# A change to a kernel

A Trainium2 kernel in Tile for eight cores. Each change is traced through the code before it is run; then its result is given, and at the end why.

## The kernel

This version passes the check below.

~~~python
import numpy as np
import concourse.bass as bass
import concourse.tile as tile
from concourse import mybir
from contextlib import ExitStack
F32 = mybir.dt.float32
BF16 = mybir.dt.bfloat16
U8 = mybir.dt.uint8
AF = mybir.ActivationFunctionType
ALU = mybir.AluOpType
AX = mybir.AxisListType
GROUPS = [list(range(8))]
PI = float(np.pi)
TH_MAX = 190.0
MAGIC = 12582912.0
NH = 256
def input_shard_spec():
    return {"L0_attn_x": (("core_a", "core_b"), "hbm", None)}
def run(*gens):
    gens = list(gens)
    while gens:
        for g in list(gens):
            try:
                next(g)
            except StopIteration:
                gens.remove(g)
def kernel(tc, ins, outs):
    with ExitStack() as st:
        _body(tc, ins, outs, st)
def _body(tc, ins, outs, st):
    nc = tc.nc
    out = outs[0]
    I = {k.replace("L0_attn_", "").replace("L0_ffn_", ""): v[tuple([slice(None)] * len(v.shape))] for k, v in ins.items()}
    cp = st.enter_context(tc.sbuf_pool(name="const", bufs=1))
    wp = st.enter_context(tc.sbuf_pool(name="wts", bufs=1))
    sp = st.enter_context(tc.sbuf_pool(name="act", bufs=1))
    hp = st.enter_context(tc.sbuf_pool(name="hid", bufs=4))
    pp = st.enter_context(tc.psum_pool(name="ps", bufs=2))
    ve, se, ge, te = nc.vector, nc.scalar, nc.gpsimd, nc.tensor
    PB = {"g": 2, "G": 1, "acc": 1, "h1": 2, "h2": 2}
    def ps(tag, name, shape=(128, 512), dt=F32):
        return pp.tile(list(shape), dt, tag=tag, name=name, bufs=PB[tag])
    def S(name, shape, dt=F32):
        return sp.tile(list(shape), dt, name=name)
    def C(name, shape, dt=F32):
        return cp.tile(list(shape), dt, name=name)
    ET = mybir.EngineType
    st.enter_context(tc.manual_schedule(engines={ET.PE, ET.Activation, ET.DVE, ET.Pool}))
    se.preload_act_table_set("silu_and_others")
    wrm = C("wrm", (128, 512), BF16)
    ve.memset(wrm[:], 1.0)
    def warm(n, tag):
        wps = ps(tag, "wps")
        for _ in range(n):
            te.matmul(wps[:], lhsT=wrm[:, 0:128], rhs=wrm[:], start=True, stop=True)
    warm(4, "g")
    pid = ve.partition_id()
    prev = ve.snap((pid // 2) * 2)
    pidv = ve.snap(pid)
    dma = nc.sync.dma_start
    x_sb = [S(f"x_sb{h}", (128, 2, 128), BF16) for h in range(2)]
    xview = I["x"][0].rearrange("(h p i) d -> h p i d", h=2, i=2)
    for h in range(2):
        dma(out=x_sb[h][:], in_=xview[h])
    rw_b = C("rw_b", (128, 8), BF16)
    dma(out=rw_b[:], in_=I["rw"])
    rb_b = C("rb_b", (128, 8), BF16)
    dma(out=rb_b[:], in_=I["rb"].partition_broadcast(128))
    ipw = I["in_proj_w"]
    cw_b = C("cw_b", (96, 3, 4), BF16)
    dma(out=cw_b[:], in_=I["conv_w"].rearrange("(j p) k -> p j k", p=96))
    wx = wp.tile([96, 3, 128], BF16, name="wx")
    dma(out=wx[:], in_=ipw[256:544, :].rearrange("(j p) d -> p j d", p=96))
    prm_b = C("prm_b", (128, 4), BF16)
    dma(out=prm_b[:, 0:1], in_=I["norm1_w"].unsqueeze(1))
    w1 = wp.tile([128, 9, 256], BF16, name="w1")
    w2 = wp.tile([128, 9, 256], BF16, name="w2")
    w3 = wp.tile([128, 9, 2, 128], BF16, name="w3")
    dma(out=w1[:, 0, :], in_=I["sw1"])
    dma(out=w2[:, 0, :], in_=I["sw2"])
    dma(out=w3[:, 0], in_=I["sw3"].rearrange("(j p) d -> p j d", p=128))
    def load_experts(a, b):
        dma(out=w1[:, 1 + a:1 + b, :], in_=I["ew1"][a:b].rearrange("e p h -> p e h"))
        dma(out=w2[:, 1 + a:1 + b, :], in_=I["ew2"][a:b].rearrange("e p h -> p e h"))
        dma(out=w3[:, 1 + a:1 + b].rearrange("p e j d -> p (e j) d"),
            in_=I["ew3"][a:b].rearrange("e (j p) d -> p (e j) d", p=128))
    load_experts(0, 2)
    load_experts(2, 5)
    load_experts(5, 8)
    cb = C("cb", (1, 288), BF16)
    dma(out=cb[:], in_=I["conv_b"].unsqueeze(0))
    wz = wp.tile([128, 2, 128], BF16, name="wz")
    dma(out=wz[:], in_=ipw[0:256, :].rearrange("(j p) d -> p j d", p=128))
    wd4 = C("wd4", (4, 129), BF16)
    dma(out=wd4[:, 0:128], in_=ipw[544:548, :])
    dma(out=wd4[:, 128:129], in_=I["dt_bias"].unsqueeze(1))
    al64 = C("al64", (64, 1), BF16)
    dma(out=al64[:], in_=I["A_log"].rearrange("h (n o) -> (h n) o", o=1))
    D_b = C("D_b", (128, 4), BF16)
    dma(out=D_b[:], in_=I["D"].partition_broadcast(128))
    dma(out=prm_b[:, 1:2], in_=I["norm2_w"].unsqueeze(1))
    gun = wp.tile([88, 2, 4, 128], BF16, name="gun")
    for q, nm in enumerate(("gate_w", "up_w")):
        dma(out=gun[:, q], in_=I[nm].rearrange("(j p) d -> p j d", p=88))
    dnn = wp.tile([128, 352], BF16, name="dnn")
    dma(out=dnn[:], in_=I["down_w"])
    won = wp.tile([128, 256], BF16, name="won")
    dma(out=won[:], in_=I["out_proj_w"])
    W = type("W", (), {})()
    ones = C("ones", (128, 128))
    ge.memset(ones[:], 1.0)
    mhalf = C("mhalf", (128, 8))
    ge.memset(mhalf[:], -0.5)
    phalf = C("phalf", (128, 8))
    ge.memset(phalf[:], 0.5)
    idf = C("idf", (128, 128))
    ge.affine_select(out=idf[:], in_=ones[:], compare_op=ALU.is_equal, fill=0.0, base=0,
                     pattern=[[-1, 128]], channel_multiplier=1)
    idb = C("idb", (128, 128), BF16)
    cmat = C("cmat", (128, 128))
    ge.tensor_scalar(out=cmat[:], in0=idf[:], scalar1=-1.0 / 128, scalar2=None, op0=ALU.add)
    rwf = C("rwf", (128, 8))
    rbf = C("rbf", (128, 8))
    def consts_a():
        W.hm = C("hm", (128, 4))
        ge.affine_select(out=W.hm[:], in_=ones[:, 0:4], compare_op=ALU.is_ge, fill=0.0, base=0,
                         pattern=[[-32, 4]], channel_multiplier=1)
        ge.affine_select(out=W.hm[:], in_=W.hm[:], compare_op=ALU.is_ge, fill=0.0, base=31,
                         pattern=[[32, 4]], channel_multiplier=-1)
        W.imr = C("imr", (128, 4))
        ge.affine_select(out=W.imr[:], in_=W.hm[:], compare_op=ALU.is_ge, fill=0.0, base=-16,
                         pattern=[[-32, 4]], channel_multiplier=1)
    def consts_b():
        zz = C("zz", (128, 64))
        ge.memset(zz[:], 0.0)
        zv = zz[:].rearrange("p (h n) -> p h n", h=4)
        W.Pm = C("Pm", (128, 4, 2, 16))
        ge.affine_select(out=W.Pm[:, :, 0, :], in_=zv, compare_op=ALU.not_equal, fill=1.0, base=-16,
                         pattern=[[-32, 4], [-1, 16]], channel_multiplier=1)
        ge.affine_select(out=W.Pm[:, :, 1, :], in_=zv, compare_op=ALU.not_equal, fill=-1.0, base=0,
                         pattern=[[-32, 4], [-1, 16]], channel_multiplier=1)
        W.Pb = C("Pb", (128, 128), BF16)
        W.Bm = C("Bm", (128, 4, 16))
        ge.affine_select(out=W.Bm[:], in_=zv, compare_op=ALU.not_equal, fill=1.0, base=-16,
                         pattern=[[-32, 4], [-1, 16]], channel_multiplier=1)
        ge.affine_select(out=W.Bm[:], in_=W.Bm[:], compare_op=ALU.not_equal, fill=1.0, base=0,
                         pattern=[[-32, 4], [-1, 16]], channel_multiplier=1)
        W.par = C("par", (128, 4, 2))
        ge.affine_select(out=W.par[:], in_=ones[:, 0:8].rearrange("p (a b) -> p a b", b=2), compare_op=ALU.not_equal,
                         fill=0.0, base=0, pattern=[[0, 4], [1, 2]], channel_multiplier=0)
        sel4f = C("sel4f", (4, 128))
        ge.affine_select(out=sel4f[:], in_=ones[0:4, :], compare_op=ALU.is_ge, fill=0.0, base=0,
                         pattern=[[1, 128]], channel_multiplier=-32)
        W.sel4 = C("sel4", (4, 128), BF16)
        ge.affine_select(out=W.sel4[:], in_=sel4f[:], compare_op=ALU.is_ge, fill=0.0, base=31,
                         pattern=[[-1, 128]], channel_multiplier=32)
        W.sel64 = C("sel64", (64, 4, 2, 16), BF16)
        W.one = C("oneN", (128, NH))
        W.hh = [S(f"hh{h}", (128, 2, 132)) for h in range(2)]
        W.LL = S("LL", (128, 513))
        W.X = S("X", (128, 513), BF16)
        W.onb = C("onb", (1, 128), BF16)
        W.sc = [S(f"sc{h}", (128, 2, 4, 4, 32), BF16) for h in range(2)]
    def consts_c():
        ge.memset(W.one[:], 1.0)
        ge.memset(W.LL[:, 0:1], 0.0)
        W.e11 = C("e11", (128, 1))
        ge.memset(W.e11[:], 1e-11)
        W.e5 = C("e5", (128, 1))
        ge.memset(W.e5[:], 1e-5)
        W.tiny = C("tiny", (128, 1))
        ge.memset(W.tiny[:], 1e-30)
        for h in range(2):
            ge.memset(W.hh[h][:, :, 128:129], float(np.sqrt(128e-6)))
        ge.memset(W.onb[:], 1.0)
        ge.tensor_copy(out=W.sel64[:], in_=idf[0:64, 0:64].rearrange("p (h o n) -> p h o n", h=4, o=1).to_broadcast([64, 4, 2, 16]))
    def consts_d():
        ve.tensor_copy(out=W.Pb[:], in_=W.Pm[:].rearrange("p h r n -> p (h r n)"))
        W.im1 = C("im1", (128, 1))
        ve.reduce_sum(out=W.im1[:], in_=W.imr[:], axis=AX.X)
        W.im4 = C("im4", (128, 1))
        ve.tensor_scalar(out=W.im4[:], in0=W.im1[:], scalar1=PI / 4, scalar2=None, op0=ALU.mult)
        ve.tensor_copy(out=W.X[:, 0:1], in_=W.im1[:])
        W.odd = C("odd", (128, 1))
        ve.tensor_copy(out=W.odd[:], in_=W.par[:].rearrange("p a b -> p (a b)")[:, bass.ds(pidv, 1)])
        W.hmo = C("hmo", (128, 4))
        ve.tensor_scalar(out=W.hmo[:], in0=W.hm[:], scalar1=W.odd[:], scalar2=None, op0=ALU.mult)
    def rpow(dst, src, tag, eps, mul=1.0):
        n = src.shape[-1]
        t = S(f"rp{tag}", (128, n))
        ve.tensor_scalar(out=t[:], in0=src, scalar1=mul, scalar2=eps, op0=ALU.mult, op1=ALU.add)
        ge.tensor_tensor(out=dst, in0=t[:], in1=mhalf[:, 0:n], op=ALU.pow)
    def stats(src, tag):
        mv = S(f"mv{tag}", (128, 2, 2))
        bs = S(f"bs{tag}", (128, 2, 6))
        for i in range(2):
            ve.bn_stats(out=bs[:, i, :], in_=src[:, i, :])
        for i in range(2):
            ve.bn_aggr(out=mv[:, i, :], in_=bs[:, i, :])
        return mv
    class Half:
        pass
    prw = ps("G", "prw", (128, 8))
    def front(src, tag, acc, pt="g", H=None):
        H = H or Half()
        H.acc, H.first = acc
        raw = src.dtype == F32
        pR = ps("g", "pR", (128, NH), F32 if raw else BF16)
        for i in range(2):
            te.transpose(pR[:, 128 * i:128 * i + 128], src[:, i, :], idf[:] if raw else idb[:])
        mv = stats(src, tag)
        rs = S(f"rs{tag}", (128, 2))
        rpow(rs[:], mv[:, :, 1], tag, 1e-5)
        yield H
        xTf = S(f"xTf{tag}", (128, NH))
        se.copy(out=xTf[:], in_=pR[:])
        yield
        pl = ps(pt, "pl", (128, 16))
        for i in range(2):
            te.matmul(pl[:, 8 * i:8 * i + 8], lhsT=xTf[:, 128 * i:128 * i + 128], rhs=W.rwc[:], start=True, stop=True)
        yield
        xn = S(f"xn{tag}", (128, 2, 128), BF16)
        for i in range(2):
            ve.tensor_scalar(out=xn[:, i, :], in0=src[:, i, :], scalar1=mv[:, i, 0:1],
                             scalar2=rs[:, i:i + 1], op0=ALU.subtract, op1=ALU.mult)
        yield
        lg = S(f"lg{tag}", (128, 2, 8))
        for i in range(2):
            ve.scalar_tensor_tensor(out=lg[:, i, :], in0=pl[:, 8 * i:8 * i + 8], scalar=rs[:, i:i + 1], in1=rbf[:], op0=ALU.mult, op1=ALU.add)
        pT = ps("g", "pT", (128, NH), BF16)
        for i in range(2):
            te.transpose(pT[:, 128 * i:128 * i + 128], xn[:, i, :], idb[:])
        yield
        m8 = S(f"m8{tag}", (128, 2, 8))
        ve.max(out=m8[:, 0, :], in_=lg[:, 0, :])
        H.xTb = S(f"xTb{tag}", (128, NH), BF16)
        ve.tensor_copy(out=H.xTb[:], in_=pT[:])
        ve.max(out=m8[:, 1, :], in_=lg[:, 1, :])
        nsm = S(f"sm{tag}", (128, 2, 1))
        ve.scalar_tensor_tensor(out=nsm[:], in0=m8[:, :, 0:1], scalar=-1.0, in1=m8[:, :, 1:2], op0=ALU.mult, op1=ALU.subtract)
        th = S(f"th{tag}", (128, 2, 8))
        mk = S(f"mk{tag}", (128, 2, 8))
        for i in range(2):
            ve.tensor_scalar(out=mk[:, i, :], in0=lg[:, i, :], scalar1=m8[:, i, 1:2], scalar2=0.5, op0=ALU.is_ge, op1=ALU.mult)
        yield
        for i in range(2):
            se.activation(out=th[:, i, :], in_=lg[:, i, :], func=AF.Tanh, scale=2.0, bias=nsm[:, i, :])
        H.gt = S(f"gt{tag}", (128, 2, 8), BF16)
        ve.scalar_tensor_tensor(out=H.gt[:], in0=th[:], scalar=1.0, in1=mk[:], op0=ALU.add, op1=ALU.mult)
        H.xg, H.s1, H.hb, H.p1 = {0: H.xTb}, {}, {}, {}
        yield
    def e_gate(H, e, eng=None):
        if e == 0:
            return
        G = ps("G", "G", (128, NH))
        for i in range(2):
            te.matmul(G[:, 128 * i:128 * i + 128], lhsT=H.gt[:, i, e - 1:e].to_broadcast([128, 128]),
                      rhs=idb[:], start=True, stop=True)
        Gs = hp.tile([128, NH], BF16, tag="Gs", name="Gs")
        se.copy(out=Gs[:], in_=G[:])
        xg = hp.tile([128, NH], BF16, tag="xg", name="xg")
        (eng or ge).tensor_tensor(out=xg[:], in0=H.xTb[:], in1=Gs[:], op=ALU.mult)
        H.xg[e] = xg
    def e_h1m(H, e):
        H.p1[e] = h1 = ps("h1", "h1", (128, 2, NH))
        for j in range(2):
            te.matmul(h1[:, j, :], lhsT=w1[:, e, 128 * j:128 * j + 128], rhs=H.xTb[:], start=True, stop=True)
    def e_h1s(H, e):
        s1 = hp.tile([128, 2, NH], BF16, tag="s1", name="s1")
        se.activation(out=s1[:], in_=H.p1.pop(e)[:], func=AF.Silu)
        H.s1[e] = s1
    def e_h1(H, e):
        e_h1m(H, e)
        e_h1s(H, e)
    def e_h2(H, e):
        h2 = ps("h2", "h2", (128, 2, NH))
        for j in range(2):
            te.matmul(h2[:, j, :], lhsT=w2[:, e, 128 * j:128 * j + 128], rhs=H.xg[e][:], start=True, stop=True)
        hb = hp.tile([128, 2, NH], BF16, tag="hb", name="hb")
        ve.tensor_tensor(out=hb[:], in0=h2[:], in1=H.s1[e][:], op=ALU.mult)
        H.hb[e] = hb
    def e_out(H, e):
        for j in range(2):
            for i in range(2):
                te.matmul(H.acc[:, i, :], lhsT=H.hb[e][:, j, 128 * i:128 * i + 128], rhs=w3[:, e, j, :],
                          start=(H.first and e == 0 and j == 0 and i == 0), stop=(e == 8 and j == 1), skip_group_check=True)
    def moe_steps(HA, HB):
        seq = [(HA, e) for e in range(9)] + [(HB, e) for e in range(9)]
        e_h1(HA, 0)
        e_h1m(HA, 1)
        e_h2(HA, 0)
        e_gate(HA, 1, ve)
        e_h1s(HA, 1)
        e_h1m(HA, 2)
        e_gate(HA, 2)
        yield 0
        e_h2(HA, 1)
        e_gate(HA, 3)
        e_h1s(HA, 2)
        e_out(HA, 0)
        e_gate(HA, 4)
        yield 1
        n = len(seq)
        for k in range(2, n + 2):
            if k + 3 < 9:
                e_gate(*seq[k + 3])
            if k + 1 < n:
                e_h1(*seq[k + 1])
            if k < n:
                e_h2(*seq[k])
            if k > 2:
                e_out(*seq[k - 2])
            if 10 <= k + 2 < n:
                e_gate(*seq[k + 2])
            yield k
    def prep():
        prm = C("prm", (128, 2))
        ge.tensor_copy(out=prm[:, 0:1], in_=prm_b[:, 0:1])
        n1, n2 = prm[:, 0:1], prm[:, 1:2]
        W.WU = wp.tile([128, 4, 288], BF16, name="WU")
        wxs = wp.tile([96, 4, 3, 128], BF16, name="wxs")
        for k in range(4):
            ge.tensor_tensor(out=wxs[:, k], in0=wx[:], in1=cw_b[:, :, k:k + 1].to_broadcast([96, 3, 128]), op=ALU.mult)
        yield
        for k in range(4):
            b = ps("g", "wu", (128, 288))
            for j in range(3):
                te.matmul(b[:, 96 * j:96 * j + 96], lhsT=wxs[:, k, j, :], rhs=idb[0:96, 0:96], start=True, stop=True)
            yield
            ve.tensor_scalar(out=W.WU[:, k, :], in0=b[:], scalar1=n1, scalar2=None, op0=ALU.mult)
        W.WZ = wp.tile([128, 384], BF16, name="WZ")
        b = ps("g", "wzp", (128, 386))
        for j in range(2):
            te.matmul(b[:, 128 * j:128 * j + 128], lhsT=wz[:, j, :], rhs=idb[:], start=True, stop=True)
        te.matmul(b[:, 256:384], lhsT=wd4[:, 0:128], rhs=W.sel4[:], start=True, stop=True)
        te.matmul(b[:, 384:385], lhsT=W.sel4[:], rhs=wd4[:, 128:129], start=True, stop=True)
        te.matmul(b[:, 385:386], lhsT=W.sel64[:].rearrange("p h r n -> p (h r n)"), rhs=al64[:], start=True, stop=True)
        yield
        se.mul(out=W.WZ[:], in_=b[:, 0:384], mul=n1)
        W.rowp = C("rowp", (128, 2))
        ve.tensor_copy(out=W.rowp[:], in_=b[:, 384:386])
        W.nA = C("nA", (128, 1))
        ve.tensor_scalar(out=W.nA[:], in0=W.rowp[:, 1:2], scalar1=-1.0, scalar2=None, op0=ALU.mult)
        W.DI = wp.tile([128, 4, 4, 32], BF16, name="DI")
        ge.tensor_scalar(out=prm[:, 1:2], in0=prm_b[:, 1:2], scalar1=float(np.sqrt(128.0)), scalar2=None, op0=ALU.mult)
        yield
        ge.tensor_tensor(out=W.DI[:], in0=idf[:].rearrange("p (b o t) -> p b o t", b=4, o=1).to_broadcast([128, 4, 4, 32]),
                         in1=D_b[:].rearrange("p (a h o) -> p a h o", a=1, o=1).to_broadcast([128, 4, 4, 32]), op=ALU.mult)
        W.n2 = n2
        yield
    def prep_o():
        W.WD = wp.tile([128, 3, 128], BF16, name="WD")
        W.WO = wp.tile([128, 2, 128], BF16, name="WO")
        b = ps("G", "wdo", (128, 640), BF16)
        for j in range(2):
            te.transpose(b[:, 128 * j:128 * j + 128], won[:, 128 * j:128 * j + 128], idb[:])
            te.transpose(b[:, 256 + 128 * j:256 + 128 * j + 128], dnn[:, 128 * j:128 * j + 128], idb[:])
        te.transpose(b[0:96, 512:640], dnn[:, 256:352], idb[:])
        yield
        se.copy(out=W.WO[:], in_=b[:, 0:256].rearrange("p (j d) -> p j d", j=2))
        se.copy(out=W.WD[:, 0:2, :], in_=b[:, 256:512].rearrange("p (j d) -> p j d", j=2))
        se.copy(out=W.WD[0:96, 2, :], in_=b[0:96, 512:640])
        yield
    W.WG = wp.tile([128, 2, 352], BF16, name="WG")
    def prep_g(q):
        b = ps("G", "wg", (128, 352))
        for j in range(4):
            te.matmul(b[:, 88 * j:88 * j + 88], lhsT=gun[:, q, j, :], rhs=idb[0:88, 0:88], start=True, stop=True)
        ve.tensor_scalar(out=W.WG[:, q, :], in0=b[:], scalar1=W.n2, scalar2=None, op0=ALU.mult)
    accT = ps("acc", "acc1", (128, 2, 2, 128))
    fa, fb_ = front(x_sb[0], "a0", (accT[:, 0], True), "h2"), front(x_sb[1], "a1", (accT[:, 1], False))
    pr = prep()
    ve.tensor_copy(out=idb[:], in_=idf[:])
    W.Kz = [S(f"Kz{h}", (128, 2, 640), BF16) for h in range(2)]
    se.mul(out=W.Kz[0][:].rearrange("p i x -> p (i x)"), in_=ones[:, 0:1].to_broadcast([128, 1280]), mul=0.0)
    consts_a()
    consts_b()
    HA = next(fa)
    W.rwc = C("rwc", (128, 8))
    ve.tensor_scalar(out=rwf[:], in0=rw_b[:], scalar1=0.5, scalar2=None, op0=ALU.mult)
    HB = next(fb_)
    warm(1, "h1")
    te.matmul(prw[:], lhsT=cmat[:], rhs=rwf[:], start=True, stop=True)
    ve.tensor_scalar(out=rbf[:], in0=rb_b[:], scalar1=0.5, scalar2=None, op0=ALU.mult)
    next(fa)
    next(fb_)
    se.copy(out=W.rwc[:], in_=prw[:])
    next(fa)
    next(fa)
    next(fa)
    next(fb_)
    for i in range(2):
        se.mul(out=W.Kz[1][:, i], in_=ones[:, 0:1].to_broadcast([128, 640]), mul=0.0)
    next(pr)
    run(fa)
    consts_c()
    x1 = [None, None]
    xl = [None, None]
    xrT = S("xrT", (128, 515), BF16)
    M = [Half(), Half()]
    def m1(h, acc):
        x1[h] = S(f"x1_{h}", (128, 2, 128))
        ve.scalar_tensor_tensor(out=x1[h][:], in0=acc[:], scalar=0.5, in1=x_sb[h][:], op0=ALU.mult, op1=ALU.add)
        mv = stats(x1[h], f"b{h}")
        rr = S(f"rr{h}", (128, 2))
        rl = S(f"rl{h}", (128, 2))
        def lin():
            xl[h] = S(f"xl{h}", (128, 2, 128))
            for i in range(2):
                ge.tensor_scalar(out=xl[h][:, i, :], in0=x1[h][:, i, :], scalar1=mv[:, i, 0:1],
                                 scalar2=rl[:, i:i + 1], op0=ALU.subtract, op1=ALU.mult)
        if h == 0:
            rpow(rr[:], mv[:, :, 1], f"b2{h}", 1e-11, 1.0 + 1e-6)
        else:
            se.activation(out=rr[:], in_=mv[:, :, 1], func=AF.Ln, scale=1.0 + 1e-6, bias=W.e11[:])
            se.activation(out=rl[:], in_=mv[:, :, 1], func=AF.Ln, bias=W.e5[:])
            se.activation(out=rr[:], in_=rr[:], func=AF.Exp, scale=-0.5)
            se.activation(out=rl[:], in_=rl[:], func=AF.Exp, scale=-0.5)
            lin()
        yield
        xr = S(f"xr{h}", (128, 2, 128), BF16)
        pT = ps("g", "pTb", (128, NH), BF16)
        for i in range(2):
            ve.tensor_scalar(out=xr[:, i, :], in0=x1[h][:, i, :], scalar1=mv[:, i, 0:1],
                             scalar2=rr[:, i:i + 1], op0=ALU.subtract, op1=ALU.mult)
        yield
        for i in range(2):
            te.transpose(pT[:, 128 * i:128 * i + 128], xr[:, i, :], idb[:])
        yield
        if h == 1:
            M[h].hsend = S("hsend", (128, 4), BF16)
            ve.tensor_copy(out=M[h].hsend[:].rearrange("c (p i) -> c i p", i=2), in_=pT[:].rearrange("c (i p) -> c i p", i=2)[:, :, 126:128])
        ve.tensor_copy(out=xrT[:, 3 + NH * h:3 + NH * h + NH].rearrange("c (p i) -> c i p", i=2), in_=pT[:].rearrange("c (i p) -> c i p", i=2))
        yield
        if h == 0:
            rpow(rl[:], mv[:, :, 1], f"b1{h}", 1e-5)
            lin()
        yield
    ubc = [S(f"ubc{h}", (128, 2, 288), BF16) for h in range(2)]
    def p_b(tag):
        pu = ps(tag, "pu", (128, 288))
        te.matmul(pu[:], lhsT=W.onb[:], rhs=cb[:], start=True, stop=False)
        return pu
    def p_u(h, i, pu):
        for k in range(4):
            c0 = 128 * (2 * h + i) + k
            te.matmul(pu[:], lhsT=xrT[:, c0:c0 + 128], rhs=W.WU[:, k, :], start=False, stop=(k == 3))
    def m_z(h, tag="h2"):
        m = M[h]
        pz = ps(tag, "pz", (128, 2, NH))
        for j in range(2):
            te.matmul(pz[:, j, :], lhsT=W.WZ[:, 128 * j:128 * j + 128], rhs=xrT[:, 3 + NH * h:3 + NH * h + NH], start=True, stop=True)
        m.sz = S(f"sz{h}", (128, 2, NH), BF16)
        se.activation(out=m.sz[:], in_=pz[:], func=AF.Silu)
    pdt = [None, None]
    ev = [S(f"ev{h}", (128, NH)) for h in range(2)]
    def m_dt(h):
        pdt[h] = ps("g", "pdt", (128, NH))
        te.matmul(pdt[h][:], lhsT=W.WZ[:, 256:384], rhs=xrT[:, 3 + NH * h:3 + NH * h + NH], start=True, stop=True)
        ve.tensor_scalar(out=ev[h][:], in0=pdt[h][:], scalar1=W.rowp[:, 0:1], scalar2=40.0, op0=ALU.add, op1=ALU.min)
    bcx = S("bcx", (128, 4, 32))
    bc1 = S("bc1", (128, 32))
    def after_a():
        g = m1(0, HA.acc)
        next(g)
        yield
        yield
        next(g)
        yield
        next(g)
        yield
        next(g)
        yield
        m_dt(0)
        yield
        run(g)
        yield
    ag = after_a()
    for k in moe_steps(HA, HB):
        if k == 0:
            consts_d()
        if k >= 1:
            next(fb_, None)
        if k >= 4:
            next(pr, None)
        if k >= 10:
            next(ag, None)
    run(ag)
    run(pr)
    mx = m1(1, HB.acc)
    LL, X = W.LL, W.X
    tht = [S(f"tht{h}", (128, NH)) for h in range(2)]
    l1 = [S(f"l1{h}", (128, NH)) for h in range(2)]
    tau = [S(f"tau{h}", (128, NH)) for h in range(2)]
    ph = [S(f"ph{h}", (128, NH)) for h in range(2)]
    kk = [S(f"kk{h}", (128, NH)) for h in range(2)]
    eQ = [S(f"eQ{h}", (128, NH), BF16) for h in range(2)]
    eK = [S(f"eK{h}", (128, NH), BF16) for h in range(2)]
    dQ = [S(f"dQ{h}", (128, 8, 32)) for h in range(2)]
    dK = [S(f"dK{h}", (128, 8, 32)) for h in range(2)]
    mid = S("mid", (128, 16, 1))
    sA = C("sA", (128, 1))
    if True:
        se.preload_act_table_set("natural_log_exp_and_others")
        se.activation(out=sA[:], in_=W.rowp[:, 1:2], func=AF.Exp, scale=0.5)
        def dt_a(h):
            se.activation(out=ev[h][:], in_=ev[h][:], func=AF.Exp)
            se.activation(out=ev[h][:], in_=ev[h][:], func=AF.Ln, bias=1.0)
        def dt_t(h):
            ve.scalar_tensor_tensor(out=tht[h][:], in0=pdt[h][:], scalar=W.rowp[:, 0:1], in1=ev[h][:], op0=ALU.add, op1=ALU.max)
            ve.tensor_scalar(out=tht[h][:], in0=tht[h][:], scalar1=sA[:], scalar2=TH_MAX, op0=ALU.mult, op1=ALU.min)
        def dt_b(h):
            se.activation(out=l1[h][:], in_=tht[h][:], func=AF.Square)
            se.activation(out=l1[h][:], in_=l1[h][:], func=AF.Ln, bias=1.0)
        def dt_s(h):
            o = NH * h
            ve.tensor_tensor_scan(out=LL[:, 1 + o:1 + o + NH], data0=W.one[:], data1=l1[h][:],
                                  initial=(0.0 if h == 0 else LL[:, o:o + 1]), op0=ALU.mult, op1=ALU.add)
            LLv = LL[:, 1 + o:1 + o + NH].rearrange("p (c t) -> p c t", t=32)
            LLe = LL[:, o:o + NH].rearrange("p (c t) -> p c t", t=32)
            yield
            mv_ = LLv[:, :, 15:16].to_broadcast([128, 8, 32])
            ve.tensor_tensor(out=dQ[h][:], in0=LLv, in1=mv_, op=ALU.subtract)
            ge.tensor_tensor(out=dK[h][:], in0=LLe, in1=mv_, op=ALU.subtract)
            yield
            ve.tensor_copy(out=mid[:, 8 * h:8 * h + 8], in_=LLv[:, :, 15:16])
            yield
        def dt_k(h):
            ge.tensor_tensor(out=eK[h][:], in0=eK[h][:], in1=tht[h][:], op=ALU.mult)
        def dt_q(h):
            se.activation(out=eQ[h][:], in_=dQ[h][:].rearrange("p c t -> p (c t)"), func=AF.Exp, scale=-0.5)
        def dt_x(h):
            se.activation(out=eK[h][:], in_=dK[h][:].rearrange("p c t -> p (c t)"), func=AF.Exp, scale=0.5, bias=W.nA[:])
        dt_a(0)
        next(mx)
        pus = {ti: p_b("h1" if ti > 1 else "h2") for ti in (1, 2, 3, 0)}
        p_u(0, 1, pus[1])
        po_ = prep_o()
        next(po_)
        dt_t(0)
        next(mx)
        run(po_)
        dt_b(0)
        next(mx)
        warm(3, "G")
        next(mx)
        m_dt(1)
        hall = S("hall", (128, 8, 4), BF16)
        with tc.collective(replica_groups=GROUPS, shared_outs=[hall[:]], sems=1) as cc:
            (recv,) = cc.sems
            inc = cc.remote_dma_broadcast_einops(hall[:], M[1].hsend[:], remote_sem=recv, repeat="R p f -> S p R f")
            cc.wait_inc(recv, inc, acquire=[hall[:]])
        s0, s1_ = dt_s(0), dt_s(1)
        for ti in (2, 3):
            p_u(1, ti - 2, pus[ti])
        next(s0)
        dt_a(1)
        next(s0)
        dt_t(1)
        run(s0)
        ve.tensor_scalar(out=xrT[:, 0:3], in0=hall[:].rearrange("p r f -> p (r f)")[:, bass.ds(prev * 4 + 1, 3)],
                         scalar1=W.odd[:], scalar2=None, op0=ALU.mult)
        p_u(0, 0, pus[0])
        warm(12, "G")
        ebx = S("ebx", (128, 4, 32))
        slot = {1: 0, 2: 1, 3: 2, 0: 3}
        def bc_e(tis):
            for ti in tis:
                se.activation(out=ebx[:, slot[ti], :], in_=pus[ti][:, 256:288], func=AF.Exp, scale=-1.0)
        bcv = bcx[:].rearrange("p i (r n) -> p i r n", r=2)
        sq = S("sq", (128, 4, 2, 16))
        ss = S("ss", (128, 8))
        ea = S("ea", (128, 16))
        em = S("em", (128, 16, 1))
        fE = S("fE", (128, 16, 1))
        da = S("da", (128, 16))
        hL = S("hL", (128, 1))
        def bc_l(a, b):
            se.activation(out=ebx[:, a:b], in_=ebx[:, a:b], func=AF.Ln, bias=1.0)
        def bc_x(a, b):
            se.activation(out=ebx[:, a:b], in_=ebx[:, a:b], func=AF.Exp, scale=-1.0)
        def bc_v(tis):
            for ti in tis:
                ve.tensor_tensor(out=bcx[:, ti, :], in0=pus[ti][:, 256:288], in1=ebx[:, slot[ti], :], op=ALU.mult)
            a, b = tis[0], tis[-1] + 1
            ve.tensor_tensor(out=sq[:, a:b], in0=bcv[:, a:b], in1=bcv[:, a:b], op=ALU.mult)
            ve.tensor_reduce(out=ss[:].rearrange("p (i r) -> p i r", i=4)[:, a:b], in_=sq[:, a:b], axis=AX.X, op=ALU.add)
        bc_e((1, 2, 3))
        bc_l(0, 3)
        bc_x(0, 3)
        bc_v((1, 2, 3))
        dt_b(1)
        next(s1_)
        bc_e((0,))
        dt_q(0)
        bc_l(3, 4)
        dt_x(0)
        bc_x(3, 4)
        next(s1_)
        run(s1_)
        dt_k(0)
        ve.tensor_scalar(out=hL[:], in0=LL[:, 512:513], scalar1=-0.5, scalar2=None, op0=ALU.mult)
        bc_v((0,))
        ve.tensor_tensor(out=da[:, 0:15], in0=mid[:, 1:16, 0], in1=mid[:, 0:15, 0], op=ALU.subtract)
        ve.tensor_tensor(out=da[:, 15:16], in0=LL[:, 512:513], in1=mid[:, 15:16, 0], op=ALU.subtract)
        prep_g(0)
        dt_q(1)
        dt_x(1)
        dt_k(1)
        se.activation(out=ss[:], in_=ss[:], func=AF.Ln, bias=W.tiny[:])
        se.activation(out=em[:], in_=mid[:], func=AF.Exp, scale=-0.5)
        se.activation(out=ss[:], in_=ss[:], func=AF.Exp, scale=0.5)
        se.activation(out=fE[:], in_=mid[:], func=AF.Exp, scale=0.5, bias=hL[:])
        se.activation(out=ea[:], in_=da[:], func=AF.Exp, scale=-0.5)
        ve.tensor_scalar(out=ss[:], in0=ss[:], scalar1=1e-6, scalar2=None, op0=ALU.add)
        ve.reciprocal(out=ss[:], in_=ss[:])
        bcn = S("bcn", (128, 4, 2, 16), BF16)
        ve.tensor_tensor(out=bcn[:], in0=bcv, in1=ss[:].rearrange("p (i r o) -> p i r o", r=2, o=1).to_broadcast([128, 4, 2, 16]), op=ALU.mult)
        bcr = S("bcr", (128, 2, 4, 8, 16), BF16)
        for r in range(2):
            ve.tensor_copy(out=bcr[:, r], in_=bcn[:, :, r, :].unsqueeze(2).to_broadcast([128, 4, 8, 16]))
        prep_g(1)
        pbc = [None, None]
        for h in range(2):
            pbc[h] = ps("g", "pbc", (128, 2, NH))
            for r in range(2):
                for i in range(2):
                    te.matmul(pbc[h][:, r, 128 * i:128 * i + 128], lhsT=bcr[:, r, 2 * h + i].rearrange("p a b -> p (a b)"), rhs=idb[:], start=True, stop=True)
        se.preload_act_table_set("sigmoid_and_others")
        for h in range(2):
            se.activation(out=ev[h][:], in_=l1[h][:], func=AF.Sigmoid, scale=-0.5)
        warm(9, "G")
        BT = [S(f"BT{h}", (128, NH), BF16) for h in range(2)]
        BE = [S(f"BE{h}", (128, NH), BF16) for h in range(2)]
        CT = [S(f"CT{h}", (128, NH), BF16) for h in range(2)]
        Qbd = [S(f"Qbd{h}", (128, 4, NH), BF16) for h in range(2)]
        Kd = [S(f"Kd{h}", (128, NH), BF16) for h in range(2)]
        QF = [S(f"QF{h}", (128, 8, 32), BF16) for h in range(2)]
        ki = [S(f"ki{h}", (128, NH), mybir.dt.int32) for h in range(2)]
        def b_t(h):
            ve.tensor_tensor(out=BT[h][:], in0=pbc[h][:, 0], in1=eK[h][:], op=ALU.mult)
            ge.tensor_tensor(out=BE[h][:].rearrange("p (c t) -> p c t", t=32), in0=BT[h][:].rearrange("p (c t) -> p c t", t=32),
                             in1=fE[:, 8 * h:8 * h + 8].to_broadcast([128, 8, 32]), op=ALU.mult)
        def p_s(h):
            ve.tensor_tensor_scan(out=ph[h][:], data0=W.one[:], data1=tau[h][:],
                                  initial=(W.im4[:] if h == 0 else ph[0][:, NH - 1:NH]), op0=ALU.mult, op1=ALU.add)
        def p_i(h):
            ve.tensor_scalar(out=ki[h][:], in0=ph[h][:], scalar1=1.0 / PI, scalar2=None, op0=ALU.mult)
        def p_k(h):
            ve.scalar_tensor_tensor(out=kk[h][:], in0=ph[h][:], scalar=1.0 / PI, in1=ki[h][:], op0=ALU.mult, op1=ALU.subtract)
        for h in range(2):
            ve.tensor_tensor(out=tau[h][:], in0=tht[h][:], in1=ev[h][:], op=ALU.mult)
            se.activation(out=tau[h][:], in_=tau[h][:], func=AF.Arctan)
        se.preload_act_table_set("silu_and_others")
        b_t(0)
        p_s(0)
        b_t(1)
        p_i(0)
        p_s(1)
        p_k(0)
        p_i(1)
        for h in range(1):
            ve.tensor_tensor(out=CT[h][:], in0=pbc[h][:, 1], in1=eQ[h][:], op=ALU.mult)
        p_k(1)
        for h in range(1, 2):
            ve.tensor_tensor(out=CT[h][:], in0=pbc[h][:, 1], in1=eQ[h][:], op=ALU.mult)
        abig = [S(f"abig{h}", (128, 64, 8)) for h in range(2)]
        for h in range(2):
            ge.memset(abig[h][:, :, 7:8], 0.0)
            ge.tensor_copy(out=abig[h][:, :, 0:7], in_=ea[:, 8 * h:8 * h + 7].unsqueeze(1).to_broadcast([128, 64, 7]))
        KT = [S(f"KT{h}", (128, 4, 2, 128), BF16) for h in range(2)]
        KE = [S(f"KE{h}", (128, NH), BF16) for h in range(2)]
        KET = [S(f"KET{h}", (128, 2, 128), BF16) for h in range(2)]
        Hst = [S(f"Hst{h}", (128, 64, 8), BF16) for h in range(2)]
        tE = [S(f"tE{h}", (128, 64)) for h in range(2)]
        pI, pK = [None, None], [None, None]
        px = [None, None]
        def k_a(h):
            o = NH * h
            se.activation(out=X[:, 1 + o:1 + o + NH], in_=kk[h][:], func=AF.Sin, scale=2.0 * PI * 0.9999998)
            px[h] = ps(("G", "acc")[h], "px", (128, 2 * NH))[:, 0:NH] if h == 0 else ps("acc", "px", (128, 2 * NH))
            te.matmul(px[h][:, 0:NH], lhsT=W.Pb[:], rhs=X[:, o:o + NH], start=True, stop=True)
            ve.tensor_tensor(out=KE[h][:], in0=px[h][:, 0:NH], in1=BE[h][:], op=ALU.mult)
        def k_d(h):
            ve.tensor_tensor(out=Kd[h][:], in0=px[h][:, 0:NH], in1=BT[h][:], op=ALU.mult)
        def fill(n):
            for _ in range(n):
                te.matmul(px[1][:, NH:2 * NH], lhsT=wrm[:, 0:128], rhs=wrm[:, 0:NH], start=True, stop=True)
        def k_t(h, j, src):
            if j:
                pK[h] = ps(("h2", "h1")[h], "pK", (128, 2, NH), BF16)
            for i in range(2):
                te.transpose(pK[h][:, j, 128 * i:128 * i + 128], src[:, 128 * i:128 * i + 128], idb[:])
        def k_b(h):
            se.copy(out=KET[h][:].rearrange("p i r -> p (i r)"), in_=pK[h][:, 1])
        def k_m(h, eng, bs):
            for b in bs:
                o = KT[h][:, b].rearrange("p i r -> p (i r)")
                if eng is se:
                    se.mul(out=o, in_=pK[h][:, 0], mul=W.hm[:, b:b + 1])
                else:
                    ve.tensor_scalar(out=o, in0=pK[h][:, 0], scalar1=W.hm[:, b:b + 1], scalar2=None, op0=ALU.mult)
        def k_c(h):
            pI[h] = ps(("h2", "acc")[h], "pI", (128, 64, 8))
            for i in range(2):
                for b in range(4):
                    for hd in range(4):
                        te.matmul(pI[h][32 * hd:32 * hd + 32, :, 4 * i + b], lhsT=KT[h][:, b, i, 32 * hd:32 * hd + 32],
                                  rhs=ubc[h][:, i, 64 * hd:64 * hd + 64], start=True, stop=True, skip_group_check=True)
        def k_z(h):
            for i in range(2):
                ge.tensor_copy(out=W.Kz[h][:, i].rearrange("p (b x) -> p b x", x=160)[:, :, 0:32],
                               in_=Kd[h][:, 128 * i:128 * i + 128].rearrange("p (b t) -> p b t", b=4))
        def q_a(h, eng):
            o = NH * h
            eng.tensor_tensor(out=CT[h][:], in0=CT[h][:], in1=X[:, 1 + o:1 + o + NH], op=ALU.mult)
        def q_b(h, hds, eng):
            for hd in hds:
                if eng is se:
                    se.mul(out=Qbd[h][:, hd, :], in_=CT[h][:], mul=W.hm[:, hd:hd + 1])
                else:
                    eng.tensor_scalar(out=Qbd[h][:, hd, :], in0=CT[h][:], scalar1=W.hm[:, hd:hd + 1], scalar2=None, op0=ALU.mult)
        def q_f(h):
            ge.tensor_tensor(out=QF[h][:], in0=CT[h][:].rearrange("p (c t) -> p c t", t=32),
                             in1=em[:, 8 * h:8 * h + 8].to_broadcast([128, 8, 32]), op=ALU.mult)
        def scan(h):
            ve.tensor_tensor_scan(out=Hst[h][:].rearrange("p d c -> p (d c)"), data0=pI[h][:].rearrange("p d c -> p (d c)"),
                                  data1=abig[h][:].rearrange("p d c -> p (d c)"), initial=0.0, op0=ALU.add, op1=ALU.mult)
        psc = {}
        def s_a(h, i):
            psc[h, i] = p = ps(("g", "h1")[h], "psc", (128, 4, 4, 32))
            te.matmul(p[:].rearrange("p b h t -> p (b h t)"), lhsT=idb[:], rhs=W.DI[:].rearrange("p b h t -> p (b h t)"), start=True, stop=False,
                      skip_group_check=True)
            for b in range(4):
                t0 = 128 * i + 32 * b
                te.matmul(p[:, b], lhsT=W.Kz[h][:, i, 128 * b:128 * b + 128], rhs=Qbd[h][:, :, t0:t0 + 32], start=False, stop=(b == 3), skip_group_check=True)
        def s_c(h, i):
            ge.affine_select(out=W.sc[h][:, i], in_=W.sc[h][:, i], compare_op=ALU.is_ge, fill=0.0,
                             base=0, pattern=[[32, 4], [0, 4], [1, 32]], channel_multiplier=-1)
        def s_b(h, i):
            se.copy(out=W.sc[h][:, i].rearrange("p b h t -> p (b h t)"), in_=psc[h, i][:].rearrange("p b h t -> p (b h t)"))
            s_c(h, i)
        po = [None, None]
        def o_st(h):
            po[h] = ps(("G", "h2")[h], "po", (128, 2, NH))
            c0 = max(1, 8 * h)
            for c in range(c0, 8 * h + 8):
                t0 = 32 * (c - 8 * h)
                for q in range(2):
                    te.matmul(po[h][64 * q:64 * q + 64, :, t0:t0 + 32], lhsT=Hst[(c - 1) // 8][:, :, (c - 1) % 8],
                              rhs=Qbd[h][:, q:4:2, t0:t0 + 32], start=(c == c0), stop=False, skip_group_check=True)
        def o_loc(h, i):
            for hd in range(4):
                g, q = divmod(hd, 2)
                te.matmul(po[h][64 * q:64 * q + 64, g, 128 * i:128 * i + 128], lhsT=ubc[h][:, i, 64 * hd:64 * hd + 64],
                          rhs=W.sc[h][:, i, :, hd, :], start=False, stop=False, skip_group_check=True)
        for h, i, ti in ((0, 0, 0), (1, 0, 2), (1, 1, 3)):
            se.activation(out=ubc[h][:, i, :], in_=pus[ti][:], func=AF.Silu)
        k_a(0)
        k_d(0)
        k_a(1)
        k_d(1)
        se.activation(out=ubc[0][:, 1, :], in_=pus[1][:], func=AF.Silu)
        xe = S("xe", (128, 2))
        pe_ = ps("h1", "pe_", (128, 1))
        te.matmul(pe_[:], lhsT=W.Pb[:], rhs=X[:, 512:513], start=True, stop=True)
        se.copy(out=xe[:, 1:2], in_=X[:, 512:513])
        se.copy(out=xe[:, 0:1], in_=pe_[:])
        k_t(0, 1, KE[0])
        k_t(0, 0, Kd[0])
        k_b(0)
        k_t(1, 1, KE[1])
        k_b(1)
        Rt = S("Rt", (128, 4, 2, 16), BF16)
        for r in range(2):
            ge.tensor_scalar(out=Rt[:, :, r, :], in0=W.Bm[:], scalar1=xe[:, r:r + 1], scalar2=None, op0=ALU.mult)
        k_z(0)
        pE = ps("h1", "pE", (128, 64))
        for hd in range(4):
            for h in range(2):
                for i in range(2):
                    te.matmul(pE[32 * hd:32 * hd + 32, :], lhsT=KET[h][:, i, 32 * hd:32 * hd + 32], rhs=ubc[h][:, i, 64 * hd:64 * hd + 64],
                              start=(h == 0 and i == 0), stop=(h == 1 and i == 1), skip_group_check=True)
        Es = S("Es", (128, 64), BF16)
        se.copy(out=Es[:], in_=pE[:])
        q_a(0, ve)
        k_m(0, ve, range(4))
        fill(2)
        pR = ps("G", "pR", (128, 64))
        te.matmul(pR[:], lhsT=Rt[:].rearrange("p h r n -> p (h r n)"), rhs=Es[:], start=True, stop=True)
        k_t(1, 0, Kd[1])
        ssend = S("ssend", (128, 64), BF16)
        se.copy(out=ssend[:], in_=pR[:])
        sall = S("sall", (128, 8, 64), BF16)
        with tc.collective(replica_groups=GROUPS, shared_outs=[sall[:]], sems=1) as cc:
            (recv,) = cc.sems
            inc = cc.remote_dma_broadcast_einops(sall[:], ssend[:], remote_sem=recv, repeat="R p f -> S p R f")
            cc.wait_inc(recv, inc, acquire=[sall[:]])
        k_z(1)
        k_m(1, se, (0, 1))
        fill(2)
        q_b(0, range(4), ve)
        q_f(0)
        k_c(0)
        s_a(0, 0)
        scan(0)
        s_b(0, 0)
        s_a(0, 1)
        s_b(0, 1)
        q_a(1, ge)
        m_z(0, "h1")
        ve.tensor_tensor(out=tE[0][:], in0=Hst[0][:, :, 6], in1=pI[0][:, :, 7], op=ALU.add)
        sin_ = S("sin_", (128, 4, 64), BF16)
        sv = S("sv", (128, 1, 64), BF16)
        ve.tensor_copy(out=sv[:, 0, :], in_=sall[:].rearrange("p r f -> p (r f)")[:, bass.ds(prev * 64, 64)])
        ve.tensor_tensor(out=sin_[:], in0=sv[:].to_broadcast([128, 4, 64]), in1=W.hmo[:].unsqueeze(2).to_broadcast([128, 4, 64]), op=ALU.mult)
        o_st(0)
        for i in range(2):
            o_loc(0, i)
        k_m(1, se, (2, 3))
    accT = ps("acc", "acc2", (128, 2, 2, 128))
    def chain(h):
        m = M[h]
        for g in range(2):
            te.matmul(po[h][:, g, :], lhsT=sin_[:, 2 * g:2 * g + 2, :].rearrange("p a b -> p (a b)"), rhs=QF[h][:].rearrange("p c t -> p (c t)"),
                      start=False, stop=True, skip_group_check=True)
        gz = S(f"gz{h}", (128, 2, NH), BF16)
        ve.tensor_tensor(out=gz[:], in0=po[h][:], in1=m.sz[:], op=ALU.mult)
        yield
        pho = ps("g", "pho", (128, 2, 128))
        for g in range(2):
            for i in range(2):
                te.matmul(pho[:, i, :], lhsT=gz[:, g, i:NH:2], rhs=W.WO[:, g, :],
                          start=(i == 0 and g == 0), stop=(i == 1 and g == 1), skip_group_check=True)
        hh = W.hh[h]
        ve.tensor_tensor(out=hh[:, :, 0:128], in0=pho[:], in1=xl[h][:], op=ALU.add)
        yield
        hss = S(f"hss{h}", (128, 2))
        hsq = S(f"hsq{h}", (128, 2, 132))
        for i in range(2):
            se.activation(out=hsq[:, i, 0:129], in_=hh[:, i, 0:129], func=AF.Square, accum_out=hss[:, i:i + 1])
        rh = S(f"rh{h}", (128, 2))
        ge.tensor_tensor(out=rh[:], in0=hss[:], in1=mhalf[:, 0:2], op=ALU.pow)
        yield
        hn = S(f"hn{h}", (128, 2, 128), BF16)
        pT2 = ps("g", "pT2", (128, NH), BF16)
        for i in range(2):
            ve.tensor_scalar(out=hn[:, i, :], in0=hh[:, i, 0:128], scalar1=rh[:, i:i + 1], scalar2=None, op0=ALU.mult)
            te.transpose(pT2[:, 128 * i:128 * i + 128], hn[:, i, :], idb[:])
        xh = S(f"xh{h}", (128, 2, 128))
        ge.tensor_tensor(out=xh[:], in0=x1[h][:], in1=hh[:, :, 0:128], op=ALU.add)
        yield
        hnT = S(f"hnT{h}", (128, NH), BF16)
        ve.tensor_copy(out=hnT[:], in_=pT2[:])
        yield
        fs = S(f"fs{h}", (128, 3, NH), BF16)
        fbb = S(f"fbb{h}", (128, 3, NH), BF16)
        pups = []
        for j0, nj, n in ((0, 2, 128), (2, 1, 96)):
            pg = ps("h1", "pg", (128, nj, NH))
            pu = ps("h2", "pup", (128, nj, NH))
            for j in range(nj):
                c0 = 128 * (j0 + j)
                te.matmul(pg[0:n, j, :], lhsT=W.WG[:, 0, c0:c0 + n], rhs=hnT[:], start=True, stop=True)
            se.activation(out=fs[0:n, j0:j0 + nj, :], in_=pg[0:n], func=AF.Silu)
            for j in range(nj):
                c0 = 128 * (j0 + j)
                te.matmul(pu[0:n, j, :], lhsT=W.WG[:, 1, c0:c0 + n], rhs=hnT[:], start=True, stop=True)
            pups.append(pu)
        yield
        for (j0, nj, n), pu in zip(((0, 2, 128), (2, 1, 96)), pups):
            ve.tensor_tensor(out=fbb[0:n, j0:j0 + nj, :], in0=pu[0:n], in1=fs[0:n, j0:j0 + nj, :], op=ALU.mult)
        yield
        pd = ps("g", "pd", (128, 2, 128))
        for j in range(3):
            for i in range(2):
                n = 128 if j < 2 else 96
                te.matmul(pd[:, i, :], lhsT=fbb[0:n, j, 128 * i:128 * i + 128], rhs=W.WD[0:n, j, :],
                          start=(i == 0 and j == 0), stop=(i == 1 and j == 2), skip_group_check=True)
        m.x2 = S(f"x2{h}", (128, 2, 128))
        ve.tensor_tensor(out=m.x2[:], in0=pd[:], in1=xh[:], op=ALU.add)
        yield
        f = front(m.x2, f"c{h}", (accT[:, h], h == 0), H=m.H)
        next(f)
        yield
        for _ in f:
            yield
    ca, cb_ = chain(0), chain(1)
    for h in range(2):
        M[h].H = Half()
    def adv(g, n=1):
        for _ in range(n):
            next(g, None)
    adv(ca)
    q_b(1, (2, 3), ve)
    k_c(1)
    m_z(1, "g")
    q_f(1)
    adv(ca)
    q_b(1, (0, 1), ve)
    ve.scalar_tensor_tensor(out=pI[1][:, :, 0], in0=tE[0][:], scalar=ea[:, 7:8], in1=pI[1][:, :, 0], op0=ALU.mult, op1=ALU.add)
    scan(1)
    ve.tensor_scalar(out=Hst[0][:, :, 7], in0=tE[0][:], scalar1=ea[:, 7:8], scalar2=None, op0=ALU.mult)
    s_a(1, 0)
    s_a(1, 1)
    adv(ca)
    s_b(1, 0)
    s_b(1, 1)
    o_st(1)
    o_loc(1, 0)
    adv(ca)
    o_loc(1, 1)
    adv(ca)
    adv(cb_)
    adv(ca, 2)
    adv(cb_)
    adv(ca)
    warm(3, "G")
    adv(cb_)
    adv(ca)
    warm(3, "G")
    adv(cb_)
    adv(ca)
    adv(cb_)
    adv(ca, 3)
    adv(cb_)
    adv(ca)
    adv(cb_)
    adv(ca)
    HA, HB = M[0].H, M[1].H
    ov = out.rearrange("b (s h p i) d -> h p (b s) (i d)", s=2, h=2, p=128)
    def final(h, acc):
        fin = S(f"fin{h}", (128, 2, 128), BF16)
        ve.scalar_tensor_tensor(out=fin[:], in0=acc[:], scalar=0.5, in1=M[h].x2[:], op0=ALU.mult, op1=ALU.add)
        fall = [S(f"fall{h}{j}", (64, 8, 256), BF16) for j in range(2)]
        with tc.collective(replica_groups=GROUPS, shared_outs=[f[:] for f in fall], sems=2) as cc:
            inc = [cc.remote_dma_broadcast_einops(fall[j][:], fin[64 * j:64 * j + 64].rearrange("p i d -> p (i d)"), remote_sem=cc.sems[j],
                                                  repeat="R p f -> S p R f") for j in range(2)]
            for j in range(2):
                cc.wait_inc(cc.sems[j], inc[j], acquire=[fall[j][:]])
        for j in range(2):
            dma(out=ov[h][64 * j:64 * j + 64], in_=fall[j][:])
    for k in moe_steps(HA, HB):
        adv(cb_, 2 if k == 3 else 1)
        if k == 10:
            final(0, HA.acc)
    final(1, HB.acc)
~~~

## The check

Each version is built for the chip and then run in the instruction-level simulator with its race detector on. The run must end, and the outputs must be finite and agree with the reference within bounds. A version can fail by a data race, a semaphore race, a deadlock, NaN or inf, wrong values, a read of memory that it has not written, or a refusal by the build. The simulator fills memory that was never written with NaN and refuses most reads of bytes that still belong to an earlier tile. Tile gives a tile its slot at its first write; tiles of one tag take their slots in the order in which the code first writes them, while other ready work may be reordered; a deadlock over slots is found when the kernel is built.

## Change 1, to the kernel above

~~~diff
--- before.py
+++ after.py
@@ -284,34 +284,36 @@
             for i in range(2):
                 te.matmul(H.acc[:, i, :], lhsT=H.hb[e][:, j, 128 * i:128 * i + 128], rhs=w3[:, e, j, :],
                           start=(H.first and e == 0 and j == 0 and i == 0), stop=(e == 8 and j == 1), skip_group_check=True)
-    def moe_steps(HA, HB):
+    def moe_steps(HA, HB, late=False):
         seq = [(HA, e) for e in range(9)] + [(HB, e) for e in range(9)]
+        n = len(seq)
+        gates = {1: (3,), 2: (4,), 3: (5, 6)}
+        for i in range(7, n):
+            if i != 9:
+                k = 8 if late and i == 10 else i - 3
+                gates[k] = gates.get(k, ()) + (i,)
         e_h1(HA, 0)
         e_h1m(HA, 1)
         e_h2(HA, 0)
         e_gate(HA, 1, ve)
         e_h1s(HA, 1)
         e_h1m(HA, 2)
-        e_gate(HA, 2)
+        e_gate(HA, 2, ve)
         yield 0
-        e_h2(HA, 1)
-        e_gate(HA, 3)
-        e_h1s(HA, 2)
-        e_out(HA, 0)
-        e_gate(HA, 4)
-        yield 1
-        n = len(seq)
-        for k in range(2, n + 2):
-            if k + 3 < 9:
-                e_gate(*seq[k + 3])
-            if k + 1 < n:
-                e_h1(*seq[k + 1])
-            if k < n:
-                e_h2(*seq[k])
-            if k > 2:
-                e_out(*seq[k - 2])
-            if 10 <= k + 2 < n:
-                e_gate(*seq[k + 2])
+        for k in range(1, n + 2):
+            if k == 1:
+                e_h2(HA, 1)
+                e_h1s(HA, 2)
+                e_out(HA, 0)
+            else:
+                if k + 1 < n:
+                    e_h1(*seq[k + 1])
+                if k < n:
+                    e_h2(*seq[k])
+                if k > 2:
+                    e_out(*seq[k - 2])
+            for i in sorted(gates.get(k, ())):
+                e_gate(*seq[i], ve if late and i == 10 else None)
             yield k
     def prep():
         prm = C("prm", (128, 2))
@@ -445,13 +447,13 @@
         for k in range(4):
             c0 = 128 * (2 * h + i) + k
             te.matmul(pu[:], lhsT=xrT[:, c0:c0 + 128], rhs=W.WU[:, k, :], start=False, stop=(k == 3))
-    def m_z(h, tag="h2"):
-        m = M[h]
-        pz = ps(tag, "pz", (128, 2, NH))
+    def m_zm(h, tag):
+        M[h].pz = pz = ps(tag, "pz", (128, 2, NH))
         for j in range(2):
             te.matmul(pz[:, j, :], lhsT=W.WZ[:, 128 * j:128 * j + 128], rhs=xrT[:, 3 + NH * h:3 + NH * h + NH], start=True, stop=True)
-        m.sz = S(f"sz{h}", (128, 2, NH), BF16)
-        se.activation(out=m.sz[:], in_=pz[:], func=AF.Silu)
+    def m_zs(h):
+        M[h].sz = S(f"sz{h}", (128, 2, NH), BF16)
+        se.activation(out=M[h].sz[:], in_=M[h].pz[:], func=AF.Silu)
     pdt = [None, None]
     ev = [S(f"ev{h}", (128, NH)) for h in range(2)]
     def m_dt(h):
@@ -561,7 +563,7 @@
         ve.tensor_scalar(out=xrT[:, 0:3], in0=hall[:].rearrange("p r f -> p (r f)")[:, bass.ds(prev * 4 + 1, 3)],
                          scalar1=W.odd[:], scalar2=None, op0=ALU.mult)
         p_u(0, 0, pus[0])
-        warm(12, "G")
+        warm(7, "G")
         ebx = S("ebx", (128, 4, 32))
         slot = {1: 0, 2: 1, 3: 2, 0: 3}
         def bc_e(tis):
@@ -785,7 +787,7 @@
         se.copy(out=Es[:], in_=pE[:])
         q_a(0, ve)
         k_m(0, ve, range(4))
-        fill(2)
+        fill(3)
         pR = ps("G", "pR", (128, 64))
         te.matmul(pR[:], lhsT=Rt[:].rearrange("p h r n -> p (h r n)"), rhs=Es[:], start=True, stop=True)
         k_t(1, 0, Kd[1])
@@ -797,27 +799,30 @@
             inc = cc.remote_dma_broadcast_einops(sall[:], ssend[:], remote_sem=recv, repeat="R p f -> S p R f")
             cc.wait_inc(recv, inc, acquire=[sall[:]])
         k_z(1)
-        k_m(1, se, (0, 1))
+        k_m(1, se, range(4))
+        m_zm(0, "h1")
         fill(2)
         q_b(0, range(4), ve)
         q_f(0)
+        q_a(1, ge)
         k_c(0)
         s_a(0, 0)
         scan(0)
         s_b(0, 0)
         s_a(0, 1)
         s_b(0, 1)
-        q_a(1, ge)
-        m_z(0, "h1")
+        m_zs(0)
+        k_c(1)
         ve.tensor_tensor(out=tE[0][:], in0=Hst[0][:, :, 6], in1=pI[0][:, :, 7], op=ALU.add)
         sin_ = S("sin_", (128, 4, 64), BF16)
         sv = S("sv", (128, 1, 64), BF16)
         ve.tensor_copy(out=sv[:, 0, :], in_=sall[:].rearrange("p r f -> p (r f)")[:, bass.ds(prev * 64, 64)])
         ve.tensor_tensor(out=sin_[:], in0=sv[:].to_broadcast([128, 4, 64]), in1=W.hmo[:].unsqueeze(2).to_broadcast([128, 4, 64]), op=ALU.mult)
+        ve.scalar_tensor_tensor(out=pI[1][:, :, 0], in0=tE[0][:], scalar=ea[:, 7:8], in1=pI[1][:, :, 0], op0=ALU.mult, op1=ALU.add)
+        scan(1)
         o_st(0)
         for i in range(2):
             o_loc(0, i)
-        k_m(1, se, (2, 3))
     accT = ps("acc", "acc2", (128, 2, 2, 128))
     def chain(h):
         m = M[h]
@@ -893,26 +898,25 @@
             next(g, None)
     adv(ca)
     q_b(1, (2, 3), ve)
-    k_c(1)
-    m_z(1, "g")
+    m_zm(1, "g")
+    m_zs(1)
     q_f(1)
     adv(ca)
     q_b(1, (0, 1), ve)
-    ve.scalar_tensor_tensor(out=pI[1][:, :, 0], in0=tE[0][:], scalar=ea[:, 7:8], in1=pI[1][:, :, 0], op0=ALU.mult, op1=ALU.add)
-    scan(1)
     ve.tensor_scalar(out=Hst[0][:, :, 7], in0=tE[0][:], scalar1=ea[:, 7:8], scalar2=None, op0=ALU.mult)
     s_a(1, 0)
     s_a(1, 1)
     adv(ca)
+    warm(4, "G")
     s_b(1, 0)
     s_b(1, 1)
+    adv(ca)
+    adv(ca)
+    adv(ca)
     o_st(1)
     o_loc(1, 0)
-    adv(ca)
     o_loc(1, 1)
     adv(ca)
-    adv(cb_)
-    adv(ca, 2)
     adv(cb_)
     adv(ca)
     warm(3, "G")
@@ -921,12 +925,13 @@
     warm(3, "G")
     adv(cb_)
     adv(ca)
+    adv(ca)
+    adv(ca)
     adv(cb_)
-    adv(ca, 3)
+    adv(ca)
+    adv(ca)
+    adv(ca)
     adv(cb_)
-    adv(ca)
-    adv(cb_)
-    adv(ca)
     HA, HB = M[0].H, M[1].H
     ov = out.rearrange("b (s h p i) d -> h p (b s) (i d)", s=2, h=2, p=128)
     def final(h, acc):
@@ -940,8 +945,8 @@
                 cc.wait_inc(cc.sems[j], inc[j], acquire=[fall[j][:]])
         for j in range(2):
             dma(out=ov[h][64 * j:64 * j + 64], in_=fall[j][:])
-    for k in moe_steps(HA, HB):
-        adv(cb_, 2 if k == 3 else 1)
+    for k in moe_steps(HA, HB, True):
+        adv(cb_, 2 if k in (2, 3) else 1)
         if k == 10:
             final(0, HA.acc)
     final(1, HB.acc)
~~~

### Trace

1. The diff, hunk by hunk.
- `moe_steps`: gates move into a dict keyed by `k`; gate 2 and late gate 10 multiply on `ve`. Tags `G`, `Gs`, `xg`.
- `m_z` splits into `m_zm` (PE, PSUM `pz`) and `m_zs` (ACT, `sz`).
- `warm(12, "G")` becomes 7, and `fill(2)` becomes `fill(3)`.
- `k_m(1, ...)` covers four blocks early. `m_zm(0, "h1")`, `q_a(1, ge)`, `k_c(1)`, the `pI[1]` update and `scan(1)` move earlier.
- The `ca`/`cb_` advances are reordered and `o_st(1)` follows three more `ca` steps.
- The last loop passes `late=True` and advances `cb_` twice at k = 2 and 3.

2. Gate dict. `{1:(3,), 2:(4,), 3:(5,6)}`, then i=7 goes to k=4, i=8 to k=5, and i=17 to k=14. Not late, i=10 goes to k=7; late, `gates[8]` is (10, 11). Each gate i comes before `e_h2` at k=i. The `xg` tag has 4 slots. Gate 5 (k=3) reuses gate 1's slot, read at k=1. Gate 6 reuses gate 2's, read at k=2. Gate 14 (k=11) reuses gate 10's, read at k=10. The ring holds. The `ve` multiplies take two SBUF inputs, `H.xTb` and `Gs`, which is legal.

3. In the first call, are HB's gates ready at k=7? `fb_` has made three steps before the loop and steps once after each of k=1..4, so its seventh step sets `H.gt` and `H.xg` after k=4. That precedes k=7.

4. The moved middle part. Does `k_c(1)` find its operands? `k_m(1, se, range(4))` fills all four blocks of `KT[1]`, and `ubc[1]` was written by the earlier Silu calls. Its `pI[1]` takes the one `acc` slot from `px[1]`, whose last accesses are `k_d(1)` and the second `fill(2)`; both precede it. `acc2` is first written later, in `e_out` of the second MoE, after `scan(1)` has read `pI[1]`.

5. `tE[0]` is still written before `scalar=ea[:, 7:8], in1=pI[1][:, :, 0]`, which has a single PSUM tensor input. `Hst[0][:, :, 7]` is written before `o_st(1)`, which reads it at c=8. `q_a(1, ge)` needs only `CT[1]` and `X`, both ready. This move closes on those writers.

6. `pz` for half 0 in `h1`: `pE` is released by `se.copy(out=Es[:], in_=pE[:])`, which precedes `m_zm(0, "h1")`. `m_zs(0)` releases `pz` before `s_a(1, ...)` needs `h1`. `pz` for half 1 in `g` is read at once by `m_zs(1)`.

7. `warm(4, "G")` needs the only `G` slot, held by `po[0]`. The first `adv(ca)` reads it in `gz`, so the slot is released earlier in the code.

8. Chain steps, numbered by yield: 1 `gz`, 2 `hh`, 3 `rh`, 4 `hn`/`xh`, 5 `hnT`, 6 `pg`/`pup` with `fs`, 7 `fbb`, 8 `x2`, 9 to 15 `front`. In the new order `ca` makes steps 1, 2, 3, then 4, 5, 6, then `o_st(1)` and `o_loc`, then 7.

9. At `ca` step 6 the inner loop writes two `pup` tiles, both tag `h2` (2 slots), and both stay live until step 7's `fbb`. `o_st(1)` then first-writes `po[1]`, also `h2`, before `fbb` in the code. Is this a cycle? PE waits in `o_st(1)`. DVE has nothing between steps 6 and 7 that needs `po[1]`, so `fbb` can run from `pup` (already issued on PE) and `fs` (ACT). It frees a slot and PE goes on. No cycle here.

10. Count of `cb_` before the second MoE: one after `ca` step 7, one after the first `warm(3, "G")`, then three more, so five. The old code made seven. `ca` totals 15, so HA is complete. For `cb_`, steps 6 and 7 (the FFN's `pg`/`pup` and `fbb`) now fall inside the MoE loop.

11. Trips of the last loop. After yield 0: `cb_` step 6. After yield 1: step 7. After k=2: steps 8 and 9. After k=3: steps 10 and 11. After k=4 to 7: steps 12 to 15. Gate 10 at k=8 thus finds `H.gt`. The Python order is sound, so no attribute is missing.

12. Tag `h1` at step 6. At yield 0 `p1[2]` is written but unread, as `e_h1s(HA, 2)` comes in k=1. The first `pg` takes the other slot, its Silu frees it, and the second `pg` can take that one from the free pool. This closes unless slots rotate strictly.

13. Tag `h2` at step 6. The tile of `e_h2(HA, 0)` was consumed by its `hb` multiply, so both slots can go to the two `pup` tiles. The only reader of either is step 7: `ve.tensor_tensor(out=fbb[0:n, j0:j0 + nj, :], in0=pu[0:n], ...)`.

14. The body of k=1 runs between steps 6 and 7. It calls `e_h2(HA, 1)`, whose `h2 = ps("h2", "h2", (128, 2, NH))` is a third tile of a two-slot tag. Its PE matmuls wait for a `pup` release, hence for `fbb` on DVE. The next DVE instruction in code order is that call's `ve.tensor_tensor(out=hb[:], in0=h2[:], ...)`, which waits for those matmuls. `fbb` stands behind it on DVE.

15. Could DVE take `fbb` first? The kernel opens `tc.manual_schedule(engines={ET.PE, ET.Activation, ET.DVE, ET.Pool})`, naming DVE, which indicates that DVE keeps written order; the Trainium skill's PSUM page adds that the VectorE queue is strict FIFO, so a waiting head blocks what follows. With that order the loop is closed: `hb` → `e_h2(HA, 1)` → slot → `fbb` → `hb`. In step 9 no DVE instruction stood in between, which is the difference. The semantics of `manual_schedule` are not printed. A scheduler free to hoist `fbb` would escape.

16. Later trips: after step 7 the slots alternate normally, and `pd` uses `g`. `final(0, HA.acc)` at k=10 follows `e_out(HA, 8)` in that trip. Nothing else fails.

17. Weighing: data order, ranges and operands hold in every other place. The one fault is the slot cycle on `h2` between the second MoE's k=1 and `cb_`'s steps 6 and 7. With DVE in written order it is certain on every run and would be found at build. The forecast is a deadlock, with doubt only about whether DVE's order is really fixed.

Verdict before the run: it deadlocks (chance of passing: 14 in 100).

### Result

The version deadlocked.

~~~text
concourse.bass_interp.DeadlockException: Deadlock detected!
Tile h2_1471 (needed by I-1472, InstMatmult from kernel.py::278) is waiting for a slot of tag 'h2' (without tag= or offset=, a tile's tag is its name) of pool 'ps' (bufs=2); all of that tag's slots are held by pup_1460, pup_1467.
If the tiles on a line above must be live at the same time, raise bufs= for their tag or give some of them another tag.
Core 0, ins I-1473, InstMatmult from kernel.py::278 deadlocked waiting for instruction I-1472, InstMatmult from kernel.py::278 to start in instruction I-1473
Core 0, ins I-1475, InstTensorTensor from kernel.py::280 deadlocked waiting for instruction I-1472, InstMatmult from kernel.py::278 to complete in instruction I-1475
Core 0, ins I-1475, InstTensorTensor from kernel.py::280 deadlocked waiting for instruction I-1473, InstMatmult from kernel.py::278 to complete in instruction I-1475
Core 0, ins I-1478, InstMatmult from kernel.py::285 deadlocked waiting for instruction I-1473, InstMatmult from kernel.py::278 to start in instruction I-1478
Core 0, ins I-1479, InstMatmult from kernel.py::285 deadlocked waiting for instruction I-1478, InstMatmult from kernel.py::285 to start in instruction I-1479
Core 0, ins I-1480, InstMatmult from kernel.py::285 deadlocked waiting for instruction I-1478, InstMatmult from kernel.py::285 to start in instruction I-1480
Core 0, ins I-1483, InstMatmult from kernel.py::257 deadlocked waiting for instruction I-1481, InstMatmult from 
~~~

## Trying a fix

Steps 13 to 15 found it: `pup_1460` and `pup_1467` hold both `h2` slots, so `h2_1471` starves I-1472, and DVE's I-1475 (`hb`) waits ahead of `fbb`. The repair puts `cb_` step 7 before `e_h2(HA, 1)`; pairing it with step 6 keeps the reordering.

~~~diff
--- before.py
+++ after.py
@@ -947,5 +947,5 @@
             dma(out=ov[h][64 * j:64 * j + 64], in_=fall[j][:])
     for k in moe_steps(HA, HB, True):
-        adv(cb_, 2 if k in (2, 3) else 1)
+        adv(cb_, 2 if k in (0, 3) else 1)
         if k == 10:
             final(0, HA.acc)
~~~

With both steps after yield 0, `fbb` precedes the `hb` multiply on DVE and frees both `pup` slots before `h2_1471` needs one. Step 8 then follows k=1, step 9 k=2, steps 10 and 11 k=3, and steps 12 to 15 k=4 to 7, so gate 10 at k=8 still finds `H.gt`. The message shows both `pup` tiles written, so `h1` let them through. A later fault hidden by the deadlock is the remaining risk. Chance of passing: 88 in 100.

The patched version passed the check.

The run confirms that steps 6 and 7 of `cb_` in one advance end the deadlock and that no second fault was hidden; the patched version was not run on a chip. The patch cures the fault for the check. It gives up little: steps 7 and 8 each come one trip earlier, and `fbb` no longer follows the body of k = 1. Two more `cb_` advances before the loop would be another place; that version was not run.

## Why change 1 failed

The deciding rule is in the message: a tile waits until a slot of its tag is free. The slots come back only through a read that, in DVE's written order, stands behind the multiply of the waiting tile. The printed part of the message does not show `fbb`. That last link is read from the code, and the passing patch, which only brings `cb_` steps 7 and 8 one trip forward, bears it out.

In the first kernel steps 6 and 7 of `cb_` both preceded the loop, with a single `adv(ca)` between them, `ca` step 14, which writes no `h2` tile.

On a chip. The build stops while the instructions are being ordered, so no program exists and nothing reaches a chip.

The trace in hindsight. The forecast was right. Step 14 decided it, and the message agrees with its order: two `pup` tiles, then the third tile of the tag. The counts of steps 10 and 11 hold on recounting. Step 15 rested on the unprinted meaning of `manual_schedule`; the result fits its reading that DVE did not hoist `fbb`. Step 9's case, `po[1]` written between `ca` steps 6 and 7, stays in the patched version and caused no failure there, which bears out its answer for this check.

To carry over. When a change moves where an interleaved generator is advanced, list the PSUM tiles it keeps live across each yield, and look at the code now run in that gap. If it needs a slot of the same tag when none is free, then on engines that keep written order, as under `manual_schedule` here, neither the waiting instruction nor one that depends on it may stand ahead of the releasing read on that read's own engine, or ahead of work that the read still needs on another engine.
